# A change to a kernel

A Trainium2 kernel in raw Bass. Each change is traced through the code before it is run; then its result is given, and at the end why.

## The inputs

From the reference program:

~~~python
kernel_name = 'mk_seq_postln_d1_jaxref_r8_e10f01'
~~~

The reference program's inputs, by name, type and shape:

~~~text
L0_attn_x: float32 [8, 512, 128]
L0_attn_Wq: float32 [128, 128]
L0_attn_bq: float32 [128]
L0_attn_Wk: float32 [128, 128]
L0_attn_bk: float32 [128]
L0_attn_Wv: float32 [128, 128]
L0_attn_bv: float32 [128]
L0_attn_Wo: float32 [128, 128]
L0_attn_bo: float32 [128]
L0_attn_phase_modulators: float32 [16, 16]
L0_attn_interference_weights: float32 [16]
L0_ffn_index_b: int32 [256]
L0_ffn_index_t: int32 [256]
L0_ffn_sw1: float32 [64, 128]
L0_ffn_sb1: float32 [64]
L0_ffn_sw2: float32 [64, 128]
L0_ffn_sb2: float32 [64]
L0_ffn_sw3: float32 [128, 64]
L0_ffn_sb3: float32 [128]
L0_ffn_s_ln_g: float32 [64]
L0_ffn_s_ln_b: float32 [64]
L0_ffn_sg_w: float32 [1, 128]
L0_ffn_sg_b: float32 [1]
L0_ffn_eg_w: float32 [8, 128]
L0_ffn_eg_b: float32 [8]
L0_ffn_exp_bias: float32 [8]
L0_ffn_ew1: float32 [8, 64, 128]
L0_ffn_eb1: float32 [8, 64]
L0_ffn_ew2: float32 [8, 64, 128]
L0_ffn_eb2: float32 [8, 64]
L0_ffn_ew3: float32 [8, 128, 64]
L0_ffn_eb3: float32 [8, 128]
L0_ffn_sel_ln_g: float32 [64]
L0_ffn_sel_ln_b: float32 [64]
~~~

## The kernel

This version passes the check below. Parts that the changes do not touch are left out, as marked.

~~~python
from contextlib import ExitStack
import numpy as np
import concourse.bass as bass
from concourse import mybir
ALU = mybir.AluOpType
ACT = mybir.ActivationFunctionType
AX = mybir.AxisListType
F32 = mybir.dt.float32
F32R = mybir.dt.float32r
I32 = mybir.dt.int32
I16 = mybir.dt.int16
BF16 = mybir.dt.bfloat16
P = 128
B, S, E = 8, 512, 128
H, D = 16, 8
W = 16
# ... lines 17 to 19 left out
NB = 4
NG = B // NB
T = S // P
GT = NB * T
NT = B * T
UNITS = NG * H
L = 32
SCALE = float(1.0 / np.sqrt(D))
EPS = 1e-5
MAGIC = float(1.5 * 2 ** 23)
TWO_PI_PARTS = (6.28125, 0.0019350051879882812, 3.019916050561733e-07)
RSQRT_MAGIC = float(0x5f3759df)
# ... lines 32 to 60 stand in the diff
TAIL_TILES, TAIL_CHUNKS = 4, GT // 4
HALF = TAIL_CHUNKS // 2
KERR = 2.7e-18 * 1e6
COS_ONE = 2.0 ** -12 / KERR * 0.99
B_LINKS = 5
# ... lines 66 to 74 stand in the diff
            return ctx.enter_context(nc.sbuf_tensor(name, shape, dt))
        def sem(name):
            return ctx.enter_context(nc.semaphore(name))
        x_group = sb("x_group", [P, NB * S])
        comb = sb("comb", [P, NT, E])
# ... lines 80 to 95 stand in the diff
        x_y = sb("x_y", [P, X_COLS])
        x_p = sb("x_p", [P, X_COLS])
# ... lines 98 to 106 stand in the diff
        w_head = sb("w_head", [P, 2, 3, L])
        b_head = sb("b_head", [P, 2, 3])
        c2 = sb("c2", [P, W, H])
        c2_head = sb("c2_head", [P, 1, W])
        iw = sb("iw", [P, W])
        half_pi = sb("half_pi", [P, 1])
# ... lines 113 to 120 left out
        class Chunk:
# ... lines 122 to 127 left out
            def part(self, t0, k):
# ... lines 129 to 137 left out
        loop_chunk = new_chunk(LOOP_TILES, from_loop_memory)
# ... lines 139 to 146 left out
        MT = M // P
# ... lines 148 to 162 left out
        G = 1 + EXPERTS
# ... lines 164 to 175 left out
        bound = probs[:, 1, 4 * W * H:]
        ones = bound[:, 0:P]
        w_sq = bound[:, P:3 * P]
        b_sq = bound[:, 3 * P:5 * P].rearrange("p (i e) -> p i e", i=2)
        by_head = bound[:, 5 * P:5 * P + 2 * H].rearrange("p (i h) -> p i h", i=2)
# ... lines 181 to 188 stand in the diff
        psum = ctx.enter_context(nc.psum_tensor("psum", [P, 8, S], F32))
        prep = psum[:, 0:4, :]
# ... lines 191 to 205 stand in the diff
        s = {n: sem(n) for n in names}
        x_dram = a["L0_attn_x"].rearrange("b (t p) e -> p (b t) e", p=P)
# ... lines 208 to 218 left out
        class Linked:
            def __init__(self, dve, chain, base):
                self.dve, self.chain, self.base, self.n = dve, chain, base, 0
            def __call__(self, ins):
                self.n += 1
                ins.then_inc(self.chain, 1)
                self.dve.wait_ge(self.chain, self.base + self.n)
        C_WAVE = 12
        C_TILE = W * C_WAVE
        C_UNIT = T * C_TILE
        def cos_pe(pe):
            with pe.Fori(0, UNITS) as u:
# ... lines 231 to 243 left out
                for qt in range(T):
                    n1 = u * T + (qt + 1)
# ... lines 246 to 274 left out
        def cos_dve(dve):
            with dve.Fori(0, UNITS) as u:
# ... lines 277 to 283 left out
                for qt in range(T):
                    n1 = u * T + (qt + 1)
                    base = u * C_UNIT + qt * C_TILE
# ... lines 287 to 323 left out
                nc.vector.tensor_copy(cos_small[:, 2, 0:1], cos_small[:, 1, 0:1]).then_inc(s["comb_done"], 1)
# ... lines 325 to 327 left out
        def _(sp):
# ... lines 329 to 377 left out
            for ready, act_ready, dram, src, stored in (("x1_ready", "x1_act", x1_dram, rest.x1, "x1_stored"),
# ... lines 379 to 381 left out
                sp.dma_start(dram[:, GT:GT + n, :], src[:, 0:n, :]).then_inc(s[stored], 16)
                sp.wait_ge(s[act_ready], TAIL_CHUNKS - HALF)
                sp.dma_start(dram[:, GT + n:NT, :], src[:, n:GT, :]).then_inc(s[stored], 16)
# ... lines 385 to 387 left out
        def _(pool):
            nc.gpsimd.memset(ident[:], 0.0).then_inc(s["masks_zeroed"], 1)
            nc.gpsimd.memset(minus_half[:], -0.5)
            nc.gpsimd.memset(quarter[:], 0.25)
            nc.gpsimd.memset(w_head[:], 0.0).then_inc(s["masks_zeroed"], 1)
            pool.wait_ge(s["masks_zeroed"], 2)
            nc.gpsimd.affine_select(out=ident[:], in_=ident[:], compare_op=ALU.not_equal, fill=1.0, base=0,
# ... lines 395 to 403 stand in the diff
            def rstd_pool(k, norm):
                ch, n, base = loop_chunk, k * NORMS + norm + 1, (k * NORMS + norm) * 4
# ... lines 406 to 411 left out
                pool.wait_ge(s["rstd_chain"], base + 1)
# ... lines 413 to 415 left out
                pool.wait_ge(s["rstd_chain"], base + 2)
                nc.gpsimd.tensor_tensor(t, t, quarter[:], ALU.mult).then_inc(s["rstd_chain"], 1)
                pool.wait_ge(s["rstd_chain"], base + 3)
# ... lines 419 to 429 left out
            pool.wait_ge(s["w_loaded"], 16 * 3)
# ... lines 431 to 436 left out
            fast = one_way(pool)
            with pool.If(fast == 1):
# ... lines 439 to 451 stand in the diff
                                add_rows(loop_chunk, k, k * 16 + 16)
                                rstd_pool(k, 0)
                                add_sb3(loop_chunk, k)
# ... lines 455 to 457 left out
            with pool.Else():
                pool.wait_ge(s["st_copied"], T)
# ... lines 460 to 463 left out
                pool.wait_ge(s["ffw_loaded"], 16 * 13)
                with pool.Fori(0, LOOP_CHUNKS) as k:
                    pool.wait_ge(s["c_free"], UNITS + 1)
# ... lines 467 to 490 left out
        def _(act):
# ... lines 492 to 504 left out
            for kt in range(1, T, 2):
                act.wait_ge(s["st_done"], kt + 1)
# ... lines 507 to 509 left out
            def exp_of_h(ch, k):
                act.wait_ge(s["ff_dve4"], k + 1)
                nc.scalar.activation(ch.e, ch.h[:, :, 0:HID], ACT.Exp, scale=-1.0).then_inc(s["ff_exp"], 1)
            fast = one_way(act)
            act.wait_ge(s["c2_step"], 7)
            scales = [act.alloc_register(f"scale{n}") for n in range(2)]
            with act.If(fast == 1):
                for g in range(NG):
                    with act.Fori(g * H // 2, (g + 1) * H // 2) as i:
# ... lines 519 to 535 stand in the diff
                    exp_of_h(loop_chunk, k)
            def copy_tile(stage, c, done, n=TAIL_TILES):
                ch, k, t0 = chunk_of(c)
                act.wait_ge(s[f"ff_pe{stage}"], k + 1)
                nc.scalar.activation(ch.tt[:, 0:n, :].rearrange("p k e -> p (k e)"), tail_bank(stage, c)[:, 0:n * E], ACT.Copy) \
                    .then_inc(s[done], 1)
            def scale_tiles(src, dst, chunks, done):
                for c in chunks:
                    for j in range(c * TAIL_TILES, (c + 1) * TAIL_TILES):
                        last = nc.scalar.activation(dst[:, j, :], src[:, j, :], ACT.Identity, bias=tail.shift[:, j, :],
                                                    scale=tail.rstd[:, j, :])
                    last.then_inc(s[done], 1)
# ... lines 548 to 560 left out
            nc.scalar.activation(gates, gates, ACT.Exp, scale=-1.0).then_inc(s["m_act"], 1)
            act.wait_ge(s["m_dve"], 3)
            nc.scalar.activation(moe.e, moe.h[:, :, 0:HID], ACT.Exp, scale=-1.0).then_inc(s["m_act"], 1)
            act.wait_ge(s["m_dve"], 4)
            nc.scalar.activation(pair, pair, ACT.Exp).then_inc(s["m_act"], 1)
            act.wait_ge(s["ln_ready"], 2)
            scale_tiles(tail.u, tail.u, range(0, HALF), "u_act")
            for c in range(TAIL_CHUNKS):
# ... lines 569 to 616 stand in the diff
                return psum[:, 4:8, :] if first and j % 2 else prep
            if step == 1:
                pe.wait_ge(s["staged"], n + 1)
                if not first:
                    pe.wait_ge(s["st_copied"], n * T)
                if not first:
                    pe.wait_ge(s["xg_loaded"], group * 16 + 16)
                for i in range(3):
                    for b in range(NB):
                        last = nc.tensor.matmul(prep[L * b:L * b + L, i, :], w_head[:, p, i, :],
                                                x_group[:, b * S:(b + 1) * S], start=True, stop=True)
                last.then_inc(s["proj_done"], 1)
            if 2 <= step < 2 + T:
                qt = step - 2
                if qt == 0 or (first and qt == 1):
                    pe.wait_ge(s["qkv_ready"], n + 1)
# ... lines 633 to 643 stand in the diff
                    last = nc.tensor.transpose(prep[:, 0, qt * P:(qt + 1) * P], m_pad[:, qt, :], ident[:])
                last.then_inc(s["mrow_done"], 1)
            if 4 + T <= step < 4 + 2 * T:
                kt = step - 4 - T
                if kt == 0 or (first and kt == 1):
                    pe.wait_ge(s["qa_ready"], n + 1)
                elif first:
                    pe.wait_ge(s["st_shared" if kt % 2 else "st_copied"], kt // 2)
# ... lines 652 to 688 stand in the diff
                    dve.wait_ge(s["st_done"], n * T + (kt + 1))
                    nc.vector.tensor_copy(s_t[:, p, kt * NB * S:(kt + 1) * NB * S],
                                          banks(kt).rearrange("p b q -> p (b q)")) \
                        .then_inc(s["st_copied"], 1 + T // 2 if first and kt == T - 2 else 1)
        def tile_of(bank, j, n=E):
            return bank[:, j * E:j * E + n]
        def ff_pe(pe, stage, ch, k, bank, source=None, ready=None):
# ... lines 696 to 758 left out
        def ff_dve(dve, stage, ch, k, bank, link):
            src = bank[:, 0:ch.k * E].rearrange("p (k e) -> p k e", e=E)
            if stage == 1:
                dve.wait_ge(s["ff_pe1"], k + 1)
                nc.vector.tensor_copy(ch.tt, src).then_inc(s["ff_dve1"], 1)
            if stage == 2:
                dve.wait_ge(s["ff_pe2"], k + 1)
                dve.wait_ge(s["xb_ready"], k + 1)
                dve.wait_ge(s["x1_stored"], k * 16 + 16)
                dve.wait_ge(s["out_stored"], k * 16 + 16)
                link(nc.vector.tensor_tensor(ch.y, src, ch.xb, ALU.add))
                tile_stats(ch, ch.y).then_inc(s["stats_ready"], 1)
            if stage == 2.5:
                scaled_by_pool(dve, ch, ch.y, ch.x1, k, 0).then_inc(s["x1_ready"], 1)
            if stage == 3:
                dve.wait_ge(s["ff_pe3"], k + 1)
                nc.vector.tensor_copy(ch.tt, src).then_inc(s["ff_dve3"], 1)
            if stage == 4:
                dve.wait_ge(s["ff_pe4"], k + 1)
                nc.vector.tensor_tensor(ch.h, src, rows[:, SB12:SB12 + 1, :].broadcast_to([P, ch.k, E]), ALU.add) \
                    .then_inc(s["ff_dve4"], 1)
            if stage == 5:
                dve.wait_ge(s["ff_exp"], k + 1)
                silu_times(link, ch)
            if stage == 5.5:
                tile_stats(ch, ch.u).then_inc(s["stats_ready"], 1)
            if stage == 5.7:
                link(scaled_by_pool(dve, ch, ch.u, ch.u, k, 1))
                link(nc.vector.tensor_tensor(ch.u, ch.u, rows[:, LN_S:LN_S + 1, 0:HID].broadcast_to([P, ch.k, HID]), ALU.mult))
                nc.vector.tensor_tensor(ch.u, ch.u, rows[:, LN_S:LN_S + 1, HID:E].broadcast_to([P, ch.k, HID]), ALU.add) \
                    .then_inc(s["ff_dve5"], 1)
            if stage == 6:
                dve.wait_ge(s["ff_pe6"], k + 1)
                nc.vector.tensor_copy(ch.tt[:, 0:ch.k // 2, :], src[:, 0:ch.k // 2, :]).then_inc(s["ff_dve6"], 1)
            if stage == 7:
                dve.wait_ge(s["ff_pe7"], k + 1)
                dve.wait_ge(s["x1b_ready"], k + 1)
                link(nc.vector.tensor_tensor(ch.xb, src, ch.x1b, ALU.add))
                tile_stats(ch, ch.xb).then_inc(s["stats_ready"], 1)
            if stage == 7.5:
                scaled_by_pool(dve, ch, ch.xb, ch.y, k, 2).then_inc(s["y2_ready"], 1)
# ... lines 800 to 846 left out
        def experts_hidden_dve(dve, link):
# ... lines 848 to 861 left out
            scores = gates[:, :, 1:G]
# ... lines 863 to 909 left out
        def tail_dve(dve):
            link = Linked(dve, s["chain"], LOOP_CHUNKS * CHUNK_LINKS)
            chunks = [chunk_of(c)[:2] for c in range(TAIL_CHUNKS)]
            def src(stage, c):
# ... lines 914 to 966 left out
            done = tail.part(0, GT + MT)
# ... lines 968 to 975 left out
        def _(pe):
# ... lines 977 to 985 left out
            pe.wait_ge(s["masks_ready"], 1)
# ... lines 987 to 994 left out
            pe.wait_ge(s["ffw_loaded"], 16 * 13)
            pe.wait_ge(s["x_copied"], 8)
            nc.tensor.transpose(psum[:, 7, 0:P], sw12, ident[:])
            nc.tensor.transpose(psum[:, 7, P:2 * P], sw3[:, 0, :, :].rearrange("p a h -> p (a h)"), ident[:])
            nc.tensor.transpose(psum[:, 7, 2 * P:3 * P], sw3[:, 1, :, :].rearrange("p a h -> p (a h)"), ident[:]) \
# ... lines 1000 to 1045 stand in the diff
                    pe.wait_ge(s["cs_ready"], k + 1)
                    for stage in STAGES:
                        ff_pe(pe, stage, loop_chunk, k, ff_bank, comb_chunk)
            pe.wait_ge(s["comb_done"], UNITS)
            pe.wait_ge(s["y2_ready"], LOOP_CHUNKS + 1)
            for stage in (1, 2, 3, 4, 6, 7):
# ... lines 1052 to 1059 left out
                for c in range(TAIL_CHUNKS):
                    ch, k, t0 = chunk_of(c)
                    ready = {3: (s["x1_act"], c - HALF + 1), 4: (s["tt_act"], c - HALF + 1)}[stage] if stage in (3, 4) and c >= HALF else None
                    ff_pe(pe, stage, ch, k, tail_bank(stage, c), comb[:, t0:t0 + ch.k, :], ready)
# ... lines 1064 to 1071 stand in the diff
            dve.wait_ge(s["pm_loaded"], 32)
            nc.vector.tensor_scalar(iw[:], iw[:], 1.0 / W, None, ALU.mult)
            nc.vector.tensor_scalar(pm[:, 1, :], pm[:, 0, :], float(1 / (2 * np.pi)), MAGIC, ALU.mult, ALU.add).then_inc(s["c2_step"], 1)
            dve.wait_ge(s["c2_step"], 1)
            nc.vector.tensor_scalar(pm[:, 1, :], pm[:, 1, :], MAGIC, None, ALU.subtract).then_inc(s["c2_step"], 1)
# ... lines 1077 to 1084 left out
            nc.vector.tensor_tensor(c2[:].rearrange("p w h -> p (w h)"), pm[:, 3, :], pm[:, 3, :], ALU.mult).then_inc(s["c2_step"], 1)
            def copy_x(g):
                for q in range(4):
                    dve.wait_ge(s["x_turned"], g * 4 + q + 1)
                    nc.vector.tensor_copy((x_group[:], x_next)[g][:, q * S:(q + 1) * S], psum[:, 4 + q % 2, :]).then_inc(s["x_copied"], 1)
# ... lines 1090 to 1117 stand in the diff
                link = Linked(dve, s["bound_chain"], 0)
                link(nc.vector.tensor_tensor(b_sq, b_rows[:, 0:2, :], b_rows[:, 0:2, :], ALU.mult))
# ... lines 1120 to 1127 left out
            for step in range(W):
                prep_dve(dve, step, 0, 0, first=True)
                if step == 3:
                    dve.wait_ge(s["x_squared"], 1)
                    nc.vector.tensor_reduce(x_sq[:, NT:NT + 1], x_sq[:, 0:NT], AX.X, ALU.max).then_inc(s["r_ready"], 1)
# ... lines 1133 to 1151 left out
            dve.wait_ge(s["xn_stored"], 16)
# ... lines 1153 to 1156 left out
            nc.vector.memset(psum[:, 7, :], 0.0).then_inc(s["o_copied"], 2)
            dve.wait_ge(s["c2_step"], 7)
            nc.vector.tensor_scalar(c2_last[:], c2[:, W - 1, :], LOG2_E, None, ALU.mult).then_inc(s["piece_used"], 1)
            dve.wait_ge(s["st_shared"], T // 2)
# ... lines 1161 to 1223 stand in the diff
                    link = Linked(dve, s["chain"], k * CHUNK_LINKS)
                    for stage in STAGES:
# ... lines 1226 to 1250 left out
~~~

## The check

Each version is built for the chip and then run in the instruction-level simulator with its race detector on. The run must end, and the outputs must be finite and agree with the reference within bounds. A version can fail by a data race, a semaphore race, a deadlock, NaN or inf, wrong values, a read of memory that it has not written, or a refusal by the build. The simulator fills memory that was never written with NaN and refuses most reads of bytes that still belong to an earlier tile.

## Change 1, to the kernel above

~~~diff
--- before.py
+++ after.py
@@ -32,29 +32,38 @@
 NEWTON_STEPS = 3
 SLOTS = 3
 W_GROUPS = [(0, 3), (3, 3), (6, 3), (9, 3), (12, 3), (15, 1)]
-DVE_KT = 3
+WA = W - 1
 X_COLS = NB * S
-PIECES = DVE_KT
+PIECES = T
 LOG2_E = float(np.log2(np.e))
 LOWEST_Y = -126.0
-EXP2 = (1.0000000720243355, 0.6931469729420637, 0.24022120187733026, 0.05550713283174646, 0.009675540932398906,
-        0.0013276471959171143)
-LN_K = float(np.float32(-np.log(EXP2[5])))
-K_EXP2 = tuple(c * float(np.exp(LN_K)) for c in EXP2[:5])
-PART_LINKS = (0, 2, 3, 4, 5, 6)
-PIECE_STEPS = {0: (0, 0, 1), 2: (0, 1, 2), 3: (0, 2, 4), 4: (0, 4, 5),
-               6: (1, 0, 1), 7: (1, 1, 3), 8: (1, 3, 4), 9: (1, 4, 5),
-               11: (2, 0, 1), 12: (2, 1, 3), 13: (2, 3, 5)}
-PRODUCT_STEPS = {6: 0, 11: 1, 15: 2}
-TURN_STEPS = {0: (1, 4), 1: (1, 5), 4: (0, 0), 7: (0, 1), 10: (0, 2), 13: (0, 3)}
+EXP2_A, EXP2_S, EXP2_Q, EXP2_V, EXP2_D = (1.2068494796143518, 28.58770553111555, 353.9273245574775,
+                                          4.874036037051856, -971.8423292959362)
+PIECE_OPS = 8
+PIECE_LINKS = 5
+PIECE_STEPS = {0: (0, 2), 1: (2, 5), 2: (5, 6), 3: (6, 8), 4: (8, 9), 5: (9, 11), 6: (11, 14), 7: (14, 16), 8: (16, 18),
+               9: (18, 21), 10: (21, 22), 11: (22, 23), 12: (23, 26), 13: (26, 29), 14: (29, 32)}
+PRODUCT_STEPS = {5: 0, 9: 1, 13: 2, WA + 1: 3}
+COPY_STEPS = {2: 0, 5: 1, 8: 2, 11: 3, 14: 4, WA + 1: 5}
+TURN_STEPS = {4: 0, 7: 1, 10: 2, 13: 3, WA: 4, WA + 2: 5}
+LAST_PIECE_STEPS = {0: (0, 3), 1: (3, 6), 2: (6, 8), 3: (8, 11), 4: (11, 14), 5: (14, 16), 6: (16, 19), 7: (19, 22),
+                    8: (22, 24), 9: (24, 27), 10: (27, 30), 11: (30, 32)}
+LAST_PRODUCT_STEPS = {4: 0, 7: 1, 10: 2, 12: 3}
+LAST_COPY_STEPS = {2: 0, 5: 1, 8: 2, 11: 3, 12: 4, 14: 5}
+LAST_TURN_STEPS = {4: 0, 7: 1, 10: 2, 12: 3, 13: 4, WA: 5}
 NWG = len(W_GROUPS)
+GROUP_AT = [0, 1, 2, 3, 4, 5]
+LAST_GROUP_AT = [0, 1, 2, 3, 5, 4]
 FIRST_OF = {w0: g for g, (w0, n) in enumerate(W_GROUPS)}
 LAST_OF = {w0 + n - 1: g for g, (w0, n) in enumerate(W_GROUPS)}
 SLOT_OF = {w: w - w0 for w0, n in W_GROUPS for w in range(w0, w0 + n)}
-R_S = 3 * D
-R_AUG = R_S + 2
-HIGH_BITS = -4096
-PREP_LINKS = 6
+def steps_of(u, usual, last):
+    return last if u == UNITS - 1 else usual
+def due(u, w, usual, last):
+    now = [(v, steps_of(v, usual, last).get(w + (u - v) * WA)) for v in (u - 1, u) if 0 <= v < UNITS]
+    return [(v, what) for v, what in now if what is not None]
+R_M = D
+R_AUG = D + 1
 A = D + 1
 VPAD = (SLOTS - 1) * A
 LOOP_TILES, LOOP_CHUNKS = 2, GT // 2
@@ -66,9 +75,9 @@
 E_LOADS = 16 * 11
 ALL_STORED = 16 * (1 + LOOP_CHUNKS + 2)
 MOE_DONE = 7
-FF_STEPS = {12: 1, 13: 2, 14: 2.5, 15: 3, 16: 4, 23: 5, 25: 5.5, 26: 5.7, 28: 6, 30: 7, 31: 7.5}
+FF_STEPS = {12: 1, 13: 2, 14: 2.5, 15: 3, 16: 4, 20: 5, 22: 5.5, 25: 5.7, 27: 6, 28: 7, 29: 7.5}
 NORMS = 3
-FF_EXP_STEP = 20
+FF_EXP_STEP = 18
 def postln_kernel(nc, a):
     with ExitStack() as ctx:
         def sb(name, shape, dt=F32):
@@ -80,16 +89,12 @@
         s_t = sb("s_t", [P, 2, T * NB * S])
         x_rows = s_t[:, 1, 0:NT * E].rearrange("p (j e) -> p j e", e=E)
         probs = sb("probs", [P, 2, T * NB * S])
-        probs_last = sb("probs_last", [P, (T - DVE_KT) * NB * S])
         weighted = sb("weighted", [P, SLOTS, GT * D])
         summed = sb("summed", [P, SLOTS, GT * D])
         o_sb = sb("o_sb", [P, 2, S])
         q_t = sb("q_t", [P, S])
         k_t = sb("k_t", [P, S])
         v_t = sb("v_t", [P, S])
-        q_s = sb("q_s", [P, S], F32R)
-        k_s = sb("k_s", [P, S], F32R)
-        low_rows = sb("low_rows", [P, 2, 2])
         m_pad = sb("m_pad", [P, T, P])
         v_pad = sb("v_pad", [P, 2, GT, A + 2 * VPAD])
         r_z = sb("r_z", [P, GT * SLOTS])
@@ -98,9 +103,7 @@
         x_next = x_p[:]
         x_2k = sb("x_2k", [P, X_COLS], BF16)
         x_n = x_2k[:].bitcast(I16)
-        ln_k = sb("ln_k", [P, 1])
         c2_last = sb("c2_last", [P, H])
-        high = o_sb
         ident = sb("ident", [P, P])
         w_qkv = sb("w_qkv", [P, 3, E])
         b_qkv = sb("b_qkv", [P, 3, H])
@@ -181,8 +184,8 @@
         w_sums = bound[:, 6 * P:8 * P]
         b_rows = bound[:, 8 * P:11 * P].rearrange("p (i e) -> p i e", i=3)
         b_own = bound[:, 11 * P:14 * P].rearrange("p (i e) -> p i e", i=3)
-        row_dim = bound[:, 14 * P:14 * P + 3 * D].rearrange("p (i d) -> p i d", i=3)
-        no_dim = bound[:, 15 * P:15 * P + 2].rearrange("p (i o) -> p i o", o=1)
+        row_dim = bound[:, 14 * P:14 * P + D]
+        no_dim = bound[:, 15 * P:15 * P + 1]
         x_squares = probs[:, 0, 0:NT * E].rearrange("p (j e) -> p j e", e=E)
         wave = [probs[:, i // 4, (i % 4) * NB * S:(i % 4 + 1) * NB * S].rearrange("p (b k) -> p b k", b=NB) for i in range(8)]
         cos_small = x_y[:, P:P + 3 * NB].rearrange("p (i b) -> p i b", i=3)
@@ -191,15 +194,15 @@
         o_ps = [psum[:, 4, :], psum[:, 5, :]]
         ot_ps = psum[:, 6, :].rearrange("p (j l) -> p j l", l=L)
         ff_bank = psum[:, 3, :]
-        def products_of(wg):
-            return psum[:, 7, :] if wg == NWG - 1 else o_ps[wg % 2]
-        names = ("x_loaded x2_loaded sw3_zeroed w_loaded ffw_loaded pm_loaded xg_loaded masks_zeroed b_loaded masks_ready low_step xn_stored m_ready "
+        def products_of(v, wg):
+            return psum[:, 7, :] if wg == NWG - 1 else o_ps[(v * (NWG - 1) + wg) % 2]
+        names = ("x_loaded x2_loaded sw3_zeroed w_loaded ffw_loaded pm_loaded xg_loaded masks_zeroed b_loaded masks_ready xn_stored "
                  "i_loaded i_ready e_loaded e_zeroed ew_turned ew_ready gathered scattered m_pe m_dve m_act "
                  "x_squared b_step st_shared  r_ready r_max ones_ready w_summed bound_chain flag_ready "
                  "c_free c_staged c_proj c_qkv c_vturned c_v c_scores c_angle c_cos c_max c_exp c_sum c_turned "
                  "c_copied c_out c_tile c_chain "
                  "c2_step cos_done x_turned x_copied staged proj_done qkv_ready scores_done max_done mrow_done "
-                 "qa_ready st_done st_copied exp_done pv_done o_copied ot_done rz_done norm_done sum_done comb_done prep_chain chain "
+                 "qa_ready st_done st_copied exp_done pv_done o_copied ot_done rz_done norm_done sum_done comb_done chain "
                  "ffw_turned ffw_ready xr_loaded xb_ready cs_ready x1_ready x1_stored y2_ready out_stored "
                  "ff_pe1 ff_pe2 ff_pe3 ff_pe4 ff_pe6 ff_pe7 ff_dve1 ff_dve3 ff_dve4 ff_dve5 ff_dve6 ff_exp "
                  "x1b_ready stats_ready rstd_chain rstd_ready ln_ready x1_act tt_act piece_ready piece_used piece_chain u_act y2_act").split()
@@ -395,9 +398,7 @@
                                     pattern=[[-1, P]], channel_multiplier=1).then_inc(s["masks_ready"], 1)
             def stage(n, p, done=s["staged"]):
                 h = n % H
-                for part in range(3):
-                    m = 2 if part else 3
-                    nc.gpsimd.tensor_copy(w_head[:, p, 0:m, part * D:(part + 1) * D], w_qkv[:, 0:m, bass.ds(h * D, D)])
+                nc.gpsimd.tensor_copy(w_head[:, p, :, 0:D], w_qkv[:, :, bass.ds(h * D, D)])
                 if done is s["c_staged"]:
                     nc.gpsimd.tensor_copy(c2_head[:, p, :], c2[:, :, bass.ds(h, 1)])
                 nc.gpsimd.tensor_copy(b_head[:, p, :], b_qkv[:, :, bass.ds(h, 1)]).then_inc(done, 1)
@@ -439,13 +440,13 @@
                 for g in range(NG):
                     if g == 1:
                         pool.wait_ge(s["ffw_loaded"], 16 * 13)
-                        pool.wait_ge(s["comb_done"], H)
                     with pool.Fori(g * H // 2, (g + 1) * H // 2) as i:
                         for half in range(2):
-                            pool.wait_ge(s["exp_done"], (i * 2 + half) * W + 1)
+                            pool.wait_ge(s["exp_done"], (i * 2 + half) * WA + 1)
                             stage(i * 2 + half + 1, 1 - half)
                             if g == 1 and half == 0:
                                 k = i - H // 2
+                                pool.wait_ge(s["comb_done"], H)
                                 pool.wait_ge(s["y2_ready"], k + 1)
                                 nc.gpsimd.tensor_copy(comb_chunk, comb[:, bass.ds(k * LOOP_TILES, LOOP_TILES), :]) \
                                     .then_inc(s["cs_ready"], 1)
@@ -519,17 +520,13 @@
                         for p in range(2):
                             u = i * 2 + p
                             act.wait_ge(s["st_copied"], u * T + T)
-                            for w in range(W):
-                                act.reg_load(scales[w % 2], c2[0:1, w, bass.ds(u - g * H, 1)].bitcast(I32))
-                                if g == 1 and p * W + w == FF_EXP_STEP:
+                            for w in range(WA):
+                                act.reg_load(scales[(p + w) % 2], c2[0:1, w, bass.ds(u - g * H, 1)].bitcast(I32))
+                                if g == 1 and p * WA + w == FF_EXP_STEP:
                                     exp_of_h(loop_chunk, i - H // 2)
-                                if w == W - 1:
-                                    nc.scalar.activation(probs_last[:], s_t[:, p, DVE_KT * NB * S:], ACT.Exp, bias=ln_k[:, 0:1],
-                                                         scale=scales[w % 2]).then_inc(s["exp_done"], 1)
-                                    continue
-                                act.wait_ge(s["pv_done"], u * W + (w + 2 if w > 1 else w + 1))
+                                act.wait_ge(s["pv_done"], u * WA + (w + 2))
                                 nc.scalar.activation(probs[:, (p + w) % 2, :], s_t[:, p, :], ACT.Exp,
-                                                     scale=scales[w % 2]).then_inc(s["exp_done"], 1)
+                                                     scale=scales[(p + w) % 2]).then_inc(s["exp_done"], 1)
             with act.Else():
                 cos_act(act)
                 with act.Fori(0, LOOP_CHUNKS) as k:
@@ -569,48 +566,46 @@
                 copy_tile(6, c, "ff_dve6", TAIL_TILES // 2)
             act.wait_ge(s["ln_ready"], 3)
             scale_tiles(tail.xb, tail.y, range(HALF, TAIL_CHUNKS), "y2_act")
-        def in_parts(link, which, done):
-            for i, src, dst in which:
-                last = nc.vector.tensor_scalar(high[:, i, :].bitcast(I32), src[:].bitcast(I32), HIGH_BITS, None, ALU.bitwise_and)
-            link(last)
-            for i, src, dst in which:
-                last = nc.vector.tensor_scalar(high[:, i, :], high[:, i, :], low_rows[:, i, 1:2], None, ALU.mult)
-            link(last)
-            for i, src, dst in which:
-                last = nc.vector.scalar_tensor_tensor(out=dst[:], in0=src[:], scalar=low_rows[:, i, 0:1], in1=high[:, i, :],
-                                                      op0=ALU.mult, op1=ALU.add)
-            last.then_inc(done, 1)
-        def piece_dve(dve, piece, part, u, p, h):
-            n = u * PIECES + piece
-            link = Linked(dve, s["piece_chain"], n * PART_LINKS[5] + PART_LINKS[part])
-            scores = s_t[:, p, piece * X_COLS:(piece + 1) * X_COLS]
+        def piece_dve(dve, n, op, u, p, h):
+            piece, base = u * PIECES + n, (u * PIECES + n) * PIECE_LINKS
+            scores = s_t[:, p, n * X_COLS:(n + 1) * X_COLS]
             scale = c2_last[:, h:h + 1]
-            def horner(c):
-                link(nc.vector.scalar_tensor_tensor(out=x_p[:], in0=x_p[:], scalar=c, in1=x_y[:], op0=ALU.add, op1=ALU.mult))
-            if part == 0:
-                dve.wait_ge(s["piece_ready"], n + 1)
-                link(nc.vector.tensor_scalar(x_n, scores, scale, LOWEST_Y, ALU.mult, ALU.max))
-                link(nc.vector.scalar_tensor_tensor(out=x_y[:], in0=scores, scalar=scale, in1=x_n, op0=ALU.mult, op1=ALU.subtract))
-            if part == 1:
+            if op == 0:
+                dve.wait_ge(s["piece_ready"], piece + 1)
+                nc.vector.tensor_scalar(x_n, scores, scale, LOWEST_Y, ALU.mult, ALU.max).then_inc(s["piece_chain"], 1)
+            if op == 1:
+                dve.wait_ge(s["piece_chain"], base + 1)
+                nc.vector.scalar_tensor_tensor(out=x_y[:], in0=scores, scalar=scale, in1=x_n, op0=ALU.mult, op1=ALU.subtract) \
+                    .then_inc(s["piece_chain"], 1)
+            if op == 2:
+                dve.wait_ge(s["piece_chain"], base + 2)
                 nc.vector.tensor_scalar(x_n, x_n, 127.0, 128.0, ALU.add, ALU.mult)
-                dve.wait_ge(s["piece_used"], n + 1)
-                link(nc.vector.scalar_tensor_tensor(out=x_p[:], in0=x_y[:], scalar=K_EXP2[4], in1=x_y[:], op0=ALU.add, op1=ALU.mult))
-            if part == 2:
-                horner(K_EXP2[3])
-            if part == 3:
-                horner(K_EXP2[2])
-            if part == 4:
-                horner(K_EXP2[1])
-                nc.vector.scalar_tensor_tensor(out=x_p[:], in0=x_p[:], scalar=K_EXP2[0], in1=x_2k[:],
-                                               op0=ALU.add, op1=ALU.mult).then_inc(s["piece_ready"], 1)
-            assert PART_LINKS[part] + link.n == PART_LINKS[part + 1]
-        def piece_pe(pe, piece, u, p):
-            pe.wait_ge(s["piece_ready"], u * PIECES + (piece + 2))
-            if piece == 0:
+            if op == 3:
+                dve.wait_ge(s["piece_used"], piece + 1)
+                nc.vector.scalar_tensor_tensor(out=x_p[:], in0=x_y[:], scalar=EXP2_A, in1=x_y[:], op0=ALU.add, op1=ALU.mult) \
+                    .then_inc(s["piece_chain"], 1)
+            if op == 4:
+                dve.wait_ge(s["piece_chain"], base + 3)
+                nc.vector.tensor_scalar(x_y[:], x_y[:], EXP2_V, None, ALU.add)
+            if op == 5:
+                nc.vector.scalar_tensor_tensor(out=x_p[:], in0=x_p[:], scalar=EXP2_S, in1=x_p[:], op0=ALU.add, op1=ALU.mult) \
+                    .then_inc(s["piece_chain"], 1)
+            if op == 6:
+                dve.wait_ge(s["piece_chain"], base + 4)
+                nc.vector.scalar_tensor_tensor(out=x_p[:], in0=x_p[:], scalar=EXP2_Q, in1=x_y[:], op0=ALU.add, op1=ALU.mult) \
+                    .then_inc(s["piece_chain"], 1)
+            if op == 7:
+                dve.wait_ge(s["piece_chain"], base + 5)
+                nc.vector.scalar_tensor_tensor(out=x_p[:], in0=x_p[:], scalar=EXP2_D, in1=x_2k[:], op0=ALU.add, op1=ALU.mult) \
+                    .then_inc(s["piece_ready"], 1)
+        def piece_pe(pe, n, u):
+            pe.wait_ge(s["piece_ready"], u * PIECES + (n + 2))
+            if n == 0:
                 pe.wait_ge(s["o_copied"], u * NWG + 2)
             for b in range(NB):
-                last = nc.tensor.matmul(products_of(NWG - 1)[L * b:L * b + SLOTS * A, :], v_pad[:, p, b * T + piece, VPAD:VPAD + SLOTS * A],
-                                        x_p[:, b * S:(b + 1) * S], start=(piece == 0), stop=False)
+                last = nc.tensor.matmul(products_of(u, NWG - 1)[L * b:L * b + SLOTS * A, :],
+                                        v_pad[:, u % 2, b * T + n, VPAD:VPAD + SLOTS * A],
+                                        x_p[:, b * S:(b + 1) * S], start=(n == 0), stop=(n == PIECES - 1))
             last.then_inc(s["piece_used"], 1)
         def prep_pe(pe, step, n, p, group, first=False):
             def banks(j):
@@ -633,11 +628,11 @@
                 else:
                     pe.wait_ge(s["max_done"], n * T + (qt - 1 if first else qt))
                 for b in range(NB):
-                    last = nc.tensor.matmul(banks(qt)[:, b, :], q_s[L * b:L * b + R_S, qt * P:(qt + 1) * P],
-                                            k_s[L * b:L * b + R_S, :], start=True, stop=True)
+                    last = nc.tensor.matmul(banks(qt)[:, b, :], q_t[L * b:L * b + D, qt * P:(qt + 1) * P],
+                                            k_t[L * b:L * b + D, :], start=True, stop=True)
                 last.then_inc(s["scores_done"], 1)
             if step == 2 + T:
-                pe.wait_ge(s["m_ready"], n + 1)
+                pe.wait_ge(s["max_done"], n * T + T)
                 for qt in range(T):
                     nc.tensor.transpose(prep[:, 1, qt * P:(qt + 1) * P], v_t[:, qt * P:(qt + 1) * P], ident[:])
                 for qt in range(T):
@@ -652,37 +647,28 @@
                 else:
                     pe.wait_ge(s["st_copied"], n * T + kt)
                 for b in range(NB):
-                    last = nc.tensor.matmul(banks(kt)[:, b, :], k_s[L * b:L * b + R_AUG, kt * P:(kt + 1) * P],
-                                            q_s[L * b:L * b + R_AUG, :], start=True, stop=True)
+                    last = nc.tensor.matmul(banks(kt)[:, b, :], k_t[L * b:L * b + R_AUG, kt * P:(kt + 1) * P],
+                                            q_t[L * b:L * b + R_AUG, :], start=True, stop=True)
                 last.then_inc(s["st_done"], 1)
         def prep_dve(dve, step, n, p, first=False):
             def banks(j):
                 return psum[:, 4:8, :] if first and j % 2 else prep
             if step == 1:
                 dve.wait_ge(s["proj_done"], n + 1)
-                link = Linked(dve, s["prep_chain"], n * PREP_LINKS)
                 nc.vector.tensor_scalar(v_t[:], prep[:, 2, :], b_head[:, p, 2:3], None, ALU.add)
                 nc.vector.tensor_scalar(q_t[:], prep[:, 0, :], b_head[:, p, 0:1], SCALE, ALU.add, ALU.mult)
-                link(nc.vector.tensor_scalar(k_t[:], prep[:, 1, :], b_head[:, p, 1:2], None, ALU.add))
-                in_parts(link, ((0, q_t, q_s), (1, k_t, k_s)), s["qkv_ready"])
-                dve.wait_ge(s["qkv_ready"], n + 1)
+                nc.vector.tensor_scalar(k_t[:], prep[:, 1, :], b_head[:, p, 1:2], None, ALU.add).then_inc(s["qkv_ready"], 1)
             if 2 <= step < 2 + T:
                 qt = step - 2
                 dve.wait_ge(s["scores_done"], n * T + (qt + 1))
-                nc.vector.tensor_reduce(m_pad[:, qt, :].rearrange("p (b l) -> p b l", l=L)[:, :, R_S:R_S + 1],
+                nc.vector.tensor_reduce(m_pad[:, qt, :].rearrange("p (b l) -> p b l", l=L)[:, :, R_M:R_M + 1],
                                         banks(qt), AX.X, ALU.max, negate=True).then_inc(s["max_done"], 1)
-                if qt == T - 1:
-                    dve.wait_ge(s["max_done"], n * T + T)
-                    cols = m_pad[:].rearrange("p t (b l) -> p t b l", l=L)
-                    nc.vector.tensor_copy(cols[:, :, :, R_S + 1], cols[:, :, :, R_S]).then_inc(s["m_ready"], 1)
             if step == 2 + T:
                 dve.wait_ge(s["mrow_done"], n + 1)
                 nc.vector.tensor_copy(v_pad[:, p, :, VPAD:VPAD + A].rearrange("p (b t) e -> p t b e", b=NB),
                                       prep[:, 1, :].rearrange("p (t b l) -> p t b l", t=T, b=NB)[:, :, :, 0:A])
-                link = Linked(dve, s["prep_chain"], n * PREP_LINKS + PREP_LINKS // 2)
-                link(nc.vector.tensor_tensor(q_t[:], prep[:, 0, :], q_t[:], ALU.add))
-                in_parts(link, ((0, q_t, q_s),), s["qa_ready"])
-                dve.wait_ge(s["qa_ready"], n + 1)
+                dve.wait_ge(s["qkv_ready"], n + 1)
+                nc.vector.tensor_tensor(q_t[:], prep[:, 0, :], q_t[:], ALU.add).then_inc(s["qa_ready"], 1)
             if 4 + T <= step < 4 + 2 * T:
                 kt = step - 4 - T
                 if not (first and kt % 2):
@@ -1000,46 +986,50 @@
                 .then_inc(s["ffw_turned"], 1)
             fast = one_way(pe)
             with pe.If(fast == 1):
+                def turn_products(v, at):
+                    n1 = v * NWG + (at + 1)
+                    pe.wait_ge(s["o_copied"], n1 + 2)
+                    pe.wait_ge(s["norm_done"], n1)
+                    for qt in range(T):
+                        last = nc.tensor.transpose(psum[:, 6, qt * P:(qt + 1) * P],
+                                                   o_sb[:, at % 2, qt * P:(qt + 1) * P], ident[:])
+                    last.then_inc(s["ot_done"], 1)
                 for u in range(UNITS):
                     g, p, k = u // H, u % 2, (u - H) // 2
-                    def turn_products(v, wg):
-                        n1 = v * NWG + (wg + 1)
-                        pe.wait_ge(s["o_copied"], n1 + 2)
-                        pe.wait_ge(s["norm_done"], n1)
-                        for qt in range(T):
-                            last = nc.tensor.transpose(psum[:, 6, qt * P:(qt + 1) * P],
-                                                       o_sb[:, wg % 2, qt * P:(qt + 1) * P], ident[:])
-                        last.then_inc(s["ot_done"], 1)
-                    for w in range(W):
-                        if w in PRODUCT_STEPS:
-                            piece_pe(pe, PRODUCT_STEPS[w], u, p)
-                        pe.wait_ge(s["exp_done"], u * W + (w + 1))
-                        if w in FIRST_OF:
-                            wg = FIRST_OF[w]
-                            pe.wait_ge(s["o_copied"], u * NWG + (wg + 1))
-                        c0 = VPAD - A * SLOT_OF[w]
-                        for kt in range(DVE_KT if w == W - 1 else 0, T):
-                            for b in range(NB):
-                                at = (kt * NB + b) * S
-                                last = nc.tensor.matmul(
-                                    products_of(wg)[L * b:L * b + SLOTS * A, :], v_pad[:, p, b * T + kt, c0:c0 + SLOTS * A],
-                                    probs[:, (p + w) % 2, at:at + S] if w < W - 1 else probs_last[:, b * S:(b + 1) * S],
-                                    start=(kt == 0 and w in FIRST_OF),
-                                    stop=(kt == T - 1 and w in LAST_OF))
-                        last.then_inc(s["pv_done"], 1)
-                        if w in TURN_STEPS and u >= TURN_STEPS[w][0]:
-                            turn_products(u - TURN_STEPS[w][0], TURN_STEPS[w][1])
-                        if u + 1 < UNITS:
-                            prep_pe(pe, w, u + 1, 1 - p, (u + 1) // H)
-                        if g == 1 and p * W + w in FF_STEPS:
-                            stage = FF_STEPS[p * W + w]
+                    def ff_step(m):
+                        if g == 1 and m in FF_STEPS:
+                            stage = FF_STEPS[m]
                             if stage == 1:
                                 pe.wait_ge(s["cs_ready"], k + 1)
                             if stage in (1, 6):
                                 pe.wait_ge(s["st_copied"], min(u + 1, UNITS - 1) * T + T)
                             ff_pe(pe, stage, loop_chunk, k, ff_bank, comb_chunk)
-                turn_products(UNITS - 1, NWG - 2)
-                turn_products(UNITS - 1, NWG - 1)
+                    for w in range(WA):
+                        for v, n in due(u, w, PRODUCT_STEPS, LAST_PRODUCT_STEPS):
+                            piece_pe(pe, n, v)
+                        pe.wait_ge(s["exp_done"], u * WA + (w + 1))
+                        if w in FIRST_OF:
+                            wg = FIRST_OF[w]
+                            pe.wait_ge(s["o_copied"], max(u * NWG + (wg + 1 if wg >= 2 else wg), 2))
+                        c0 = VPAD - A * SLOT_OF[w]
+                        for kt in range(T):
+                            for b in range(NB):
+                                at = (kt * NB + b) * S
+                                last = nc.tensor.matmul(
+                                    products_of(u, wg)[L * b:L * b + SLOTS * A, :], v_pad[:, p, b * T + kt, c0:c0 + SLOTS * A],
+                                    probs[:, (p + w) % 2, at:at + S],
+                                    start=(kt == 0 and w in FIRST_OF),
+                                    stop=(kt == T - 1 and w in LAST_OF))
+                        last.then_inc(s["pv_done"], 1)
+                        for v, at in due(u, w, TURN_STEPS, LAST_TURN_STEPS):
+                            turn_products(v, at)
+                        if w == 1:
+                            ff_step(p * WA + w)
+                        if u + 1 < UNITS:
+                            prep_pe(pe, w, u + 1, 1 - p, (u + 1) // H)
+                        if w != 1:
+                            ff_step(p * WA + w)
+                turn_products(UNITS - 1, LAST_TURN_STEPS[WA])
             with pe.Else():
                 cos_pe(pe)
                 with pe.Fori(0, LOOP_CHUNKS) as k:
@@ -1064,8 +1054,7 @@
             experts_down_pe(pe)
         @block.vector
         def _(dve):
-            nc.vector.memset(half_pi[:], float(np.pi / 2))
-            nc.vector.memset(ln_k[:], LN_K).then_inc(s["piece_ready"], 1)
+            nc.vector.memset(half_pi[:], float(np.pi / 2)).then_inc(s["piece_ready"], 1)
             nc.vector.memset(comb[:, NT - 3:NT - 1, :], 0.0).then_inc(s["sw3_zeroed"], 1)
             nc.vector.memset(m_pad[:], 0.0).then_inc(s["xg_loaded"], 16)
             nc.vector.memset(ones, 1.0)
@@ -1090,28 +1079,20 @@
             by_batch = ident[:].rearrange("p (b l) -> p b l", l=L)
             dve.wait_ge(s["masks_ready"], 1)
             link = Linked(dve, s["b_step"], 0)
-            for i in range(2):
-                nc.vector.tensor_reduce(row_dim[:, i, :], by_batch[:, :, 0:3 * D].rearrange("p b (m d) -> p d b m", d=D), AX.XY, ALU.add)
-            link(nc.vector.tensor_reduce(row_dim[:, 2, :], by_batch[:, :, 0:D].rearrange("p b d -> p d b"), AX.X, ALU.add))
-            link(nc.vector.tensor_reduce(no_dim, row_dim[:, 1:3, :], AX.X, ALU.add))
+            link(nc.vector.tensor_reduce(row_dim, by_batch[:, :, 0:D].rearrange("p b d -> p d b"), AX.X, ALU.add))
+            link(nc.vector.tensor_reduce(no_dim, row_dim, AX.X, ALU.add))
             nc.vector.tensor_scalar(no_dim, no_dim, -1.0, 1.0, ALU.mult, ALU.add)
             dve.wait_ge(s["b_loaded"], 16 * 3)
-            by_dim = row_dim.rearrange("p i (o d) -> p i o d", o=1).broadcast_to([P, 3, H, D])
+            by_dim = row_dim.rearrange("p (i o d) -> p i o d", i=1, o=1).broadcast_to([P, 3, H, D])
             link(nc.vector.tensor_tensor(b_own.rearrange("p i (h d) -> p i h d", d=D),
                                          b_rows.rearrange("p i (h d) -> p i h d", d=D), by_dim, ALU.mult))
             link(nc.vector.tensor_reduce(b_qkv[:], b_own.rearrange("p i (h d) -> p i h d", d=D), AX.X, ALU.add))
-            link(nc.vector.tensor_tensor(b_qkv[:, 1:3, :], b_qkv[:, 1:3, :], no_dim.broadcast_to([P, 2, H]), ALU.add))
+            link(nc.vector.tensor_scalar(b_qkv[:, 1:3, :], b_qkv[:, 1:3, :], no_dim, None, ALU.add))
             assert link.n == B_LINKS, link.n
             copy_x(0)
             dve.wait_ge(s["w_loaded"], 16 * 3)
             w_qk = w_qkv[:, 0:2, :].rearrange("p i e -> p (i e)")
             nc.vector.tensor_tensor(w_sq, w_qk, w_qk, ALU.mult).then_inc(s["ones_ready"], 1)
-            link = Linked(dve, s["low_step"], 0)
-            nc.vector.tensor_reduce(low_rows[:, 0, 0:1], by_batch[:, :, 2 * D:3 * D], AX.XY, ALU.add)
-            nc.vector.tensor_reduce(low_rows[:, 0, 1:2], by_batch[:, :, R_S + 1:R_S + 2], AX.XY, ALU.add)
-            link(nc.vector.tensor_reduce(low_rows[:, 1, 0:1], by_batch[:, :, D:2 * D], AX.XY, ALU.add))
-            link(nc.vector.tensor_tensor(low_rows[:, 0, 0:1], low_rows[:, 0, 0:1], low_rows[:, 0, 1:2], ALU.add))
-            link(nc.vector.tensor_scalar(low_rows[:, :, 1:2], low_rows[:, :, 0:1], -2.0, 1.0, ALU.mult, ALU.add))
             dve.wait_ge(s["w_summed"], 1)
             nc.vector.tensor_copy(w_sums, psum[:, 7, 0:2 * E])
             def bound_of_scores():
@@ -1161,63 +1142,68 @@
             dve.wait_ge(s["piece_used"], 1)
             fast = one_way(dve)
             with dve.If(fast == 1):
+                def copy_products(v, at):
+                    wg = steps_of(v, GROUP_AT, LAST_GROUP_AT)[at]
+                    if wg == NWG - 1:
+                        dve.wait_ge(s["piece_used"], v * PIECES + (PIECES + 1))
+                    else:
+                        dve.wait_ge(s["pv_done"], v * WA + (sum(W_GROUPS[wg]) + 3))
+                    nc.vector.tensor_copy(o_sb[:, at % 2, :], products_of(v, wg)).then_inc(s["o_copied"], 1)
+                def weigh(v, at):
+                    w0, n = W_GROUPS[steps_of(v, GROUP_AT, LAST_GROUP_AT)[at]]
+                    n1 = v * NWG + (at + 1)
+                    dve.wait_ge(s["ot_done"], n1)
+                    ot = ot_ps[:, :, 0:n * A].rearrange("p j (r e) -> p j r e", e=A)
+                    rz = r_z[:, 0:GT * n].rearrange("p (j r) -> p j r", r=n)
+                    nc.vector.reciprocal(rz, ot[:, :, :, D]).then_inc(s["rz_done"], 1)
+                    dve.wait_ge(s["rz_done"], n1 * 2 - 1)
+                    nc.vector.tensor_tensor(rz, rz, iw[:, w0:w0 + n].rearrange("p (o r) -> p o r", o=1)
+                                            .broadcast_to([P, GT, n]), ALU.mult).then_inc(s["rz_done"], 1)
+                    dve.wait_ge(s["rz_done"], n1 * 2)
+                    dst = (weighted if at else summed)[:, 0:n, :]
+                    dve.wait_ge(s["sum_done"], v * NWG + max(at, 1))
+                    nc.vector.tensor_tensor(
+                        dst.rearrange("p r (j d) -> p j r d", d=D), ot[:, :, :, 0:D],
+                        rz.rearrange("p j (r o) -> p j r o", o=1).broadcast_to([P, GT, n, D]),
+                        ALU.mult).then_inc(s["norm_done"], 1)
+                    if at:
+                        dve.wait_ge(s["norm_done"], n1 + 1)
+                        nc.vector.tensor_tensor(summed[:, 0:n, :], summed[:, 0:n, :], dst, ALU.add) \
+                            .then_inc(s["sum_done"], 1)
+                    if at == NWG - 1:
+                        vg, h = v // H, v % H
+                        dve.wait_ge(s["sum_done"], v * NWG + NWG)
+                        nc.vector.tensor_tensor(weighted[:, 0, :], summed[:, 0, :], summed[:, 1, :], ALU.add) \
+                            .then_inc(s["sum_done"], 1)
+                        dve.wait_ge(s["sum_done"], v * NWG + (NWG + 1))
+                        nc.vector.tensor_tensor(
+                            comb[:, vg * GT:(vg + 1) * GT, h * D:(h + 1) * D].rearrange("p (b t) e -> p t b e", b=NB),
+                            weighted[:, 0, :].rearrange("p (t b d) -> p t b d", t=T, b=NB),
+                            summed[:, 2, :].rearrange("p (t b d) -> p t b d", t=T, b=NB), ALU.add) \
+                            .then_inc(s["comb_done"], 1)
+                        dve.wait_ge(s["comb_done"], v + 1)
                 for u in range(UNITS):
                     g, p, k = u // H, u % 2, (u - H) // 2
                     if p == 0:
                         link = Linked(dve, s["chain"], k * CHUNK_LINKS)
-                    def weigh(v, wg):
-                        w0, n = W_GROUPS[wg]
-                        n1 = v * NWG + (wg + 1)
-                        dve.wait_ge(s["ot_done"], n1)
-                        ot = ot_ps[:, :, 0:n * A].rearrange("p j (r e) -> p j r e", e=A)
-                        rz = r_z[:, 0:GT * n].rearrange("p (j r) -> p j r", r=n)
-                        nc.vector.reciprocal(rz, ot[:, :, :, D]).then_inc(s["rz_done"], 1)
-                        dve.wait_ge(s["rz_done"], n1 * 2 - 1)
-                        nc.vector.tensor_tensor(rz, rz, iw[:, w0:w0 + n].rearrange("p (o r) -> p o r", o=1)
-                                                .broadcast_to([P, GT, n]), ALU.mult).then_inc(s["rz_done"], 1)
-                        dve.wait_ge(s["rz_done"], n1 * 2)
-                        dst = (weighted if wg else summed)[:, 0:n, :]
-                        dve.wait_ge(s["sum_done"], v * NWG + max(wg, 1))
-                        nc.vector.tensor_tensor(
-                            dst.rearrange("p r (j d) -> p j r d", d=D), ot[:, :, :, 0:D],
-                            rz.rearrange("p j (r o) -> p j r o", o=1).broadcast_to([P, GT, n, D]),
-                            ALU.mult).then_inc(s["norm_done"], 1)
-                        if wg:
-                            dve.wait_ge(s["norm_done"], n1 + 1)
-                            nc.vector.tensor_tensor(summed[:, 0:n, :], summed[:, 0:n, :], dst, ALU.add) \
-                                .then_inc(s["sum_done"], 1)
-                        if wg == NWG - 1:
-                            vg, h = v // H, v % H
-                            dve.wait_ge(s["sum_done"], v * NWG + NWG)
-                            nc.vector.tensor_tensor(weighted[:, 0, :], summed[:, 0, :], summed[:, 1, :], ALU.add) \
-                                .then_inc(s["sum_done"], 1)
-                            dve.wait_ge(s["sum_done"], v * NWG + (NWG + 1))
-                            nc.vector.tensor_tensor(
-                                comb[:, vg * GT:(vg + 1) * GT, h * D:(h + 1) * D].rearrange("p (b t) e -> p t b e", b=NB),
-                                weighted[:, 0, :].rearrange("p (t b d) -> p t b d", t=T, b=NB),
-                                summed[:, 2, :].rearrange("p (t b d) -> p t b d", t=T, b=NB), ALU.add) \
-                                .then_inc(s["comb_done"], 1)
-                            dve.wait_ge(s["comb_done"], v + 1)
-                    for w in range(W):
-                        if w in PIECE_STEPS:
-                            piece, part0, part1 = PIECE_STEPS[w]
-                            for part in range(part0, part1):
-                                piece_dve(dve, piece, part, u, p, u - g * H)
-                        if w in LAST_OF:
-                            wg = LAST_OF[w]
-                            dve.wait_ge(s["pv_done"], u * W + (w + 4))
-                            nc.vector.tensor_copy(o_sb[:, wg % 2, :], products_of(wg)).then_inc(s["o_copied"], 1)
-                        if w in TURN_STEPS and u >= TURN_STEPS[w][0]:
-                            weigh(u - TURN_STEPS[w][0], TURN_STEPS[w][1])
+                    for w in range(WA):
+                        if w in steps_of(u, PIECE_STEPS, LAST_PIECE_STEPS):
+                            for i in range(*steps_of(u, PIECE_STEPS, LAST_PIECE_STEPS)[w]):
+                                piece_dve(dve, i // PIECE_OPS, i % PIECE_OPS, u, p, u - g * H)
+                        for v, at in due(u, w, COPY_STEPS, LAST_COPY_STEPS):
+                            copy_products(v, at)
+                        for v, at in due(u, w, TURN_STEPS, LAST_TURN_STEPS):
+                            weigh(v, at)
+                        m = p * WA + w
+                        if g == 1 and w == 1 and m in FF_STEPS:
+                            ff_dve(dve, FF_STEPS[m], loop_chunk, k, ff_bank, link)
                         if u + 1 < UNITS:
                             prep_dve(dve, w, u + 1, 1 - p)
-                        m = p * W + w
-                        if g == 1 and m in FF_STEPS:
+                        if g == 1 and w != 1 and m in FF_STEPS:
                             ff_dve(dve, FF_STEPS[m], loop_chunk, k, ff_bank, link)
                     if g == 1 and p == 1:
                         assert link.n == CHUNK_LINKS, (link.n, CHUNK_LINKS)
-                weigh(UNITS - 1, NWG - 2)
-                weigh(UNITS - 1, NWG - 1)
+                weigh(UNITS - 1, LAST_TURN_STEPS[WA])
             with dve.Else():
                 cos_dve(dve)
                 with dve.Fori(0, LOOP_CHUNKS) as k:
~~~

### Trace

1. Inventory.
- Constants: `WA` = 15, `PIECES` = 4, 8 ops and 5 links per piece, new step tables, `R_M` = 8, `R_AUG` = 9, and shifted `FF_STEPS` and `FF_EXP_STEP`.
- Buffers removed: `probs_last`, `q_s`, `k_s`, `low_rows`, `ln_k`, `high`. `row_dim` and `no_dim` shrink.
- `products_of(v, wg)` alternates banks 4 and 5 across units, with bank 7 for group 5. Semaphores `low_step`, `m_ready` and `prep_chain` go.
- Pool: one copy into `w_head`, and the `comb_done` wait moves.
- ACT: 15 exps per unit, with `pv_done` waits restated.
- `piece_dve` and `piece_pe` are rewritten. Prep uses plain fp32 `q_t` and `k_t`.
- PE and DVE main loops now use `due`, with some work carried into the next unit.
- The bias setup has a one-map mask.

2. Are the bias links and shapes right? `row_dim` [P,8] is link 1, `no_dim` [P,1] link 2, `b_own` 3, the `b_qkv` reduce 4, and the `tensor_scalar` add 5, so `assert link.n == B_LINKS` holds. `no_dim` is 1 on rows with p%32 >= 8. `k_t` row 8 is therefore 1 and `v_t` row 8 is 1, because `w_head` outside 0:D stays at the memset zero. `q_t` row 8 is 0. The scalar operand is a legal [P,1] fp32 in SBUF.

3. Do the prep hazards survive without `in_parts`? `qkv_ready` rises on the `k_t` write, last of three on DVE. PE waits for it at qt 0. The maxima go to column 8 of each 32. The transposes wait `max_done, n*T+T`, replacing `m_ready`. `q_t` is updated after `mrow_done` and `qkv_ready`. PE reads `q_t` rows 0..8 after `qa_ready`, which also follows the `v_pad` copy. The next unit's `k_t` write comes after DVE has waited for all four `st_done`, in the first prep for two of them through `st_shared`. Closed.

4. Exp buffers. `LAST_OF` copies of groups 0 to 4 formerly waited `u*W + (w+4)` and now wait 15v + w0+n+3, which is the same form: 3 initial increments. ACT exp w waits 15u+w+2, which is PV of global index two earlier. Unit 1, w=0 has parity 1 and waits 17: PV 13 of unit 0 gives 14+3 = 17, and that PV used buffer (0+13)%2 = 1. Unit 0, w=0 waits 2 and w=1 waits 3, stricter than the old 1 and 2. The lines giving the three initial increments are left out, but the old copies needed all three too.

5. Piece ops for piece q, base 5q. op0 waits `piece_ready` q+1, so the previous op7 has finished with `x_2k` and op6 with `x_y`. op1 waits base+1, op2 base+2. op3 waits `piece_used` q+1: one initial plus q products. op4 waits base+3, and op5 reads `x_p` after the same wait. op6 waits base+4. Is the unmarked op4 write of `x_y` covered there? op5 is behind op4 in DVE's queue, which the Trainium skill's TensorE page calls strict FIFO, and op5 raises base+4 on completion. op7 waits base+5, which covers op2's `x_n` likewise. Five increments per piece match `PIECE_LINKS`.

6. Is the polynomial right? At y=0: 353.927*4.874 - 971.842 = 753.21. First order: 353.93 + 4.874*34.50 = 522.09, ratio 0.69315. Second: 4.874*(28.588+1.456)+34.50 = 180.94, ratio 0.24022. Third: 11.764+30.044 = 41.81, ratio 0.05551. Fourth: 7.288, ratio 0.009676. It is 2^y times 753.2. All four kt pieces of w=15 carry this factor, and so does the ones column, so `reciprocal` cancels it. Removing `LN_K` leaves nothing unscaled.

7. Piece schedule against products, usual unit. Piece 0 ends at w=3 and its product is at 5. Op 11 sits in w=6, after product 0. Op 19 sits in w=9 and waits product 1, which PE issues at the head of w=9; PE's w=8 needs only DVE's earlier `qa_ready`. Op 27 sits in w=13, product 2 at the head of 13. Product 3 falls at w=1 of the next unit. Op 3 of that unit, also w=1, waits for it, and its own input was ready at w=14. Last unit: op 3 at w=1, op 11 at w=4 with product 0 at 4, op 19 at w=7 with product 1 at 7, op 27 at w=10 with product 2 at 10, product 3 at 12 after ops end at 11. No cycle.

8. Does late product 3 meet an overwritten `v_pad[:, u%2]`? Unit u+2's prep writes it during unit u+1 at step 6, after `mrow_done`, which PE raises at w=6. PE issued the product at w=1, and the skill's TensorE page says matmuls complete in program order. Closed. `s_t` of that parity is rewritten from w=8, after all 32 ops and after PE saw later exps.

9. Product banks. Index j = 5u+wg. Reuse needs j-2 copied. For wg>=2 the count is 2+6u+(wg-1) = 6u+wg+1, as waited. For wg 0: group 3 of u-1 gives 6u. For wg 1: group 4 gives 6u+1. Unit 0 is held by max(...,2). Bank 7: piece 0 waits 6u+2, the sixth copy of u-1. In unit 31 wg=4 waits 6u+5, copy 2, done at w=8. The order [.., 5, 4] copies group 5 at w=12 with `piece_used` 4v+5, then group 4 at w=14.

10. `o_sb` reuse: copy at needs turn at-2. Usual: copies at 2,5,8,11,14,16; weighs at 4,7,10,13,15,17. Copy 4 at 14 follows weigh 2 at 10; copy 5 at 16 follows weigh 3 at 13; next copy 0 at 17 follows weigh 4 at 15; next copy 1 at 20 follows weigh 5 at 17. Last: copy 4 at 12 follows weigh 2 at 10; copy 5 at 14 follows weigh 3 at 12. Each weigh waits `ot_done`. The final `LAST_TURN_STEPS[15]` is 5, so all six are weighed. `sum_done` still rises six per unit.

11. FF bank 3. Stages 1, 2 and 6, 7 come at w=12, 13, after four `st_copied`. Stage 3 is at odd w=0, stage 4 at odd w=1 before prep. Prep step 1 uses banks 0..2. Step 2 writes bank 3 after `qkv_ready`, which DVE raises behind `ff_dve` stage 4 in its order. ACT's exp at 18 waits `ff_dve4` from 16, and DVE stage 5 at 20 follows. Stages are unchanged in number, so `CHUNK_LINKS` stands.

12. Pool at unit 16: `comb_done` 16 arrives at DVE w=2 of unit 16, while PE w=1 needs `staged` for unit 17. `stage(...)` now precedes the wait, so the circle is open. The old placement would have closed it. Hidden lines 455-457 hold the other norms and are not shown.

13. Weighing: no fault followed through. The riskiest new access is product 3 reading `v_pad` and `x_p` in the next unit, closed by `mrow_done` and by `dve.wait_ge(s["piece_used"], piece + 1)`. Remaining doubt is in unseen lines that might still count with `W` or name removed buffers. The forecast is a pass.

Verdict before the run: it passes the check (chance of passing: 85 in 100).

### Result

The version passed the check. It also gave the right result on a Trainium2 chip.

## Why change 1 passed

A near version failed with a data race:

~~~text
PsumBankConflict: PSUM bank conflict (core 0): PE WRITE(psum) and the earlier DVE WRITE(psum) both use PSUM bank 4, partitions 0-31, and nothing orders them: the earlier instruction is DVE instruction #64 and engine PE is only synchronized with DVE instructions through #63.
Prior Instruction I-14389 : DVE Memset wait:S[x_copied]>=8 out=[dt.float32@psum_set+2048:[[4096, 128], [1, 1024]]] mode=Const constant=0 
[cut]
~~~

From that version to this one:

~~~diff
--- before.py
+++ after.py
@@ -441,5 +441,4 @@
                     if g == 1:
                         pool.wait_ge(s["ffw_loaded"], 16 * 13)
-                        pool.wait_ge(s["comb_done"], H)
                     with pool.Fori(g * H // 2, (g + 1) * H // 2) as i:
                         for half in range(2):
@@ -448,4 +447,5 @@
                             if g == 1 and half == 0:
                                 k = i - H // 2
+                                pool.wait_ge(s["comb_done"], H)
                                 pool.wait_ge(s["y2_ready"], k + 1)
                                 nc.gpsimd.tensor_copy(comb_chunk, comb[:, bass.ds(k * LOOP_TILES, LOOP_TILES), :]) \
@@ -1011,8 +1011,5 @@
                         if w in FIRST_OF:
                             wg = FIRST_OF[w]
-                            if wg >= 2:
-                                pe.wait_ge(s["o_copied"], u * NWG + (wg + 1))
-                            elif u:
-                                pe.wait_ge(s["o_copied"], u * NWG + wg)
+                            pe.wait_ge(s["o_copied"], max(u * NWG + (wg + 1 if wg >= 2 else wg), 2))
                         c0 = VPAD - A * SLOT_OF[w]
                         for kt in range(T):
~~~

The weakest place is the first product of unit 0, written to PSUM bank 4. The message shows a DVE memset covering 1024 columns from +2048, which is banks 4 and 5. It waits on `x_copied` 8, and its source line is left out. The next printed memset is `nc.vector.memset(psum[:, 7, :], 0.0).then_inc(s["o_copied"], 2)`.

In the near version, wg 0 and 1 at u = 0 met neither branch (`if wg >= 2` / `elif u:`), so PE had no `o_copied` wait. The simulator found PE synchronized only through DVE #63, while the memset is #64.

This version waits `max(u * NWG + (wg + 1 if wg >= 2 else wg), 2)`. At u = 0 that is max(0,2) = 2 and max(1,2) = 2, and only the bank 7 memset's increment of 2 meets it. The wide memset's place in DVE's in-order queue is not printed, but the pass shows that it precedes this one: the restored wait is the only differing line that orders PE behind DVE there, and the race is gone. The earlier kernel was protected by `u * NWG + (wg + 1)` = 1, met by the same increment.

Later reuse also holds: wg 0 needs group 3 of u-1, count 6u, and wg 1 needs group 4, count 6u+1.

The PSUM page gives the rule that two engines on one bank and quadrant must be ordered. The message applies it.

The trace in hindsight. The forecast was right. Step 9 decided it: "Unit 0 is held by max(...,2)" names the protecting line, but not the DVE memset of banks 4 and 5 behind it. Step 13 then ranked product 3's reads as riskier. 

Step 12's circle recounts. With the near version's wait ahead of the loop, staging unit 17 needs `comb_done` 16, which DVE reaches at w=2 of unit 16 after `proj_done` at w=1. The near version therefore carries a deadlock behind its race (not run that far); this version does not have it.

Step 4 rested on left-out initial `pv_done` increments, and step 12 left lines 455-457 open. The pass settles both for the simulator.

To carry over. When a change lowers or skips a PSUM reuse wait for the first unit because no earlier copy exists, check which setup write to those banks the old wait also ordered, and evaluate the new wait at u = 0 for each group.
